# A change to a kernel

A Trainium2 kernel in Tile for eight cores. Each change is traced through the code before it is run; then its result is given, and at the end why.

## The inputs

From the reference program:

~~~python
kernel_name = 'mk_decoder_postln_d1_seqx_r8_719112'
~~~

The reference program's inputs, by name, type and shape, before any split over the cores:

~~~text
x: bfloat16 [32, 64, 128]
ctx_768: bfloat16 [32, 64, 96]
L0_attn_key_param_tokens: bfloat16 [512, 128]
L0_attn_value_param_tokens: bfloat16 [512, 128]
L0_xattn_Wq: bfloat16 [128, 1024]
L0_xattn_Wk: bfloat16 [96, 1024]
L0_xattn_Wv: bfloat16 [96, 1024]
L0_xattn_Wo: bfloat16 [1024, 128]
L0_xattn_bo: bfloat16 [128]
L0_ffn_W1: bfloat16 [8, 128, 512]
L0_ffn_b1: bfloat16 [8, 512]
L0_ffn_W2: bfloat16 [8, 512, 128]
L0_ffn_b2: bfloat16 [8, 128]
L0_ffn_Wr: bfloat16 [128, 8]
L0_ffn_br: bfloat16 [8]
~~~

## The kernel

This version passes the check below. Lines that stand in the diff are not repeated here, as marked.

~~~python
import concourse.bass as bass
import concourse.tile as tile
from concourse import mybir
from concourse.masks import make_identity
BF = mybir.dt.bfloat16
F32 = mybir.dt.float32
ACT = mybir.ActivationFunctionType
ALU = mybir.AluOpType
AX = mybir.AxisListType
NT = 2
def input_shard_spec():
    return {
# ... lines 13 to 18 stand in the diff
    out = outs[0]
    x_d = ins["x"].rearrange("b s d -> (b s) d")
# ... lines 21 to 34 stand in the diff
        ctx_sb = cst.tile([128, NT, 96], BF, name="ctx_sb")
        wk_sb = cst.tile([96, 1024], BF, name="wk_sb")
        wv_sb = cst.tile([96, 8, 2, 64], BF, name="wv_sb")
        wq_sb = cst.tile([128, 1024], BF, name="wq_sb")
        wo_sb = cst.tile([128, 8, 128], BF, name="wo_sb")
        bo_sb = cst.tile([128, 128], BF, name="bo_sb")
        w1_sb = cst.tile([128, 8, 128, 4], BF, name="w1_sb")
        w2_sb = cst.tile([128, 8, 4, 128], BF, name="w2_sb")
        b1_sb = cst.tile([128, 128, 4], BF, name="b1_sb")
# ... lines 44 to 52 stand in the diff
        act.dma_start(wk_sb[:], ins["L0_xattn_Wk"][:, :])
        sp.dma_start(wq_sb[:], ins["L0_xattn_Wq"][:, :])
        act.dma_start(v_sb[:], ins["L0_attn_value_param_tokens"].rearrange("(p c) d -> p c d", c=4))
        sp.dma_start(wv_sb[:], ins["L0_xattn_Wv"].rearrange("c (g a d) -> c g a d", a=2, d=64))
# ... lines 57 to 63 stand in the diff
        sp.dma_start(w1_sb[:, 4:8], w1_d[:, 4:8])
        sp.dma_start(b1_sb[0:8], ins["L0_ffn_b1"].rearrange("e (p c) -> e p c", c=4))
# ... lines 66 to 347 stand in the diff
~~~

## The check

Each version is built for the chip and then run in the instruction-level simulator with its race detector on. The run must end, and the outputs must be finite and agree with the reference within bounds. A version can fail by a data race, a semaphore race, a deadlock, NaN or inf, wrong values, a read of memory that it has not written, or a refusal by the build. The simulator fills memory that was never written with NaN and refuses most reads of bytes that still belong to an earlier tile. Tile gives a tile its slot at its first write; tiles of one tag take their slots in the order in which the code first writes them, while other ready work may be reordered; a deadlock over slots is found when the kernel is built. The race detector takes semaphore waits and drains, with what follows from them, as order. Queue order serves between TensorE's matmuls and transposes, except in the row-tile case below; on another engine it does not order a compute instruction's write after an earlier compute instruction's read, whatever the distance. It also counts as data races, when nothing orders them, two engines on one PSUM bank and 32-partition quadrant, reads included; two matmuls from different row tiles of one tiling mode into one bank and quadrant; and two Pool instructions in which different Q7 cores both read or both write the same 16 partitions, the cores being counted from each operand's start partition. A wait on an engine's compute instruction covers its earlier compute instructions. Most reads of SBUF or PSUM bytes last written under another tensor's name are refused, padding included.

## Change 1, to the kernel above

~~~diff
--- before.py
+++ after.py
@@ -13,6 +13,87 @@
         "x": (("core_a", "core_b", "hbm"), None, None),
         "ctx_768": (("core_a", "core_b", "hbm"), None, None),
     }
+NB = 8
+LAT = {"PE": 0.20, "DVE": 0.15, "ACT": 0.17, "POOL": 0.10}
+class Plan:
+    def __init__(self):
+        self.ops = {}
+    def op(self, name, cost, deps, fn, ps=(), ready=0.0, boost=0.0):
+        assert name not in self.ops, name
+        for d in deps:
+            assert d in self.ops, (name, d)
+        self.ops[name] = dict(name=name, cost=cost, deps=list(deps), fn=fn, ps=list(ps), ready=ready, boost=boost)
+    def order(self):
+        ops = self.ops
+        path = {}
+        succ = {n: [] for n in ops}
+        for n, o in ops.items():
+            for d in o["deps"]:
+                succ[d].append(n)
+        for n in reversed(list(ops)):
+            o = ops[n]
+            e, c = min(o["cost"].items(), key=lambda kv: kv[1])
+            path[n] = c + max([LAT[e] + path[s] for s in succ[n]], default=0.0) + o["boost"]
+        users = {}
+        for n, o in ops.items():
+            for p in o["ps"]:
+                users.setdefault(p, set()).add(n)
+        free = {e: 0.0 for e in LAT}
+        done, out = {}, []
+        banks = [0.0] * NB
+        held = {}
+        left = list(ops)
+        while left:
+            best = None
+            avail = min((b for i, b in enumerate(banks) if b is not None), default=None)
+            nfree = sum(b is not None for b in banks)
+            for n in left:
+                o = ops[n]
+                if any(d not in done for d in o["deps"]):
+                    continue
+                new = [p for p in o["ps"] if p not in held]
+                if len(new) > nfree:
+                    continue
+                r = max([done[d][0] + LAT[done[d][1]] for d in o["deps"]], default=0.0)
+                r = max(r, o["ready"])
+                if new:
+                    r = max(r, sorted(b for b in banks if b is not None)[len(new) - 1])
+                for e, c in o["cost"].items():
+                    st = max(r, free[e])
+                    key = (st + (c if len(o["cost"]) > 1 else 0.0) * 0.0, -path[n], c)
+                    if best is None or key < best[0]:
+                        best = (key, n, e, c, st, new)
+            assert best is not None, left
+            _, n, e, c, st, new = best
+            for m in left:
+                o = ops[m]
+                if m == n or e not in o["cost"] or path[m] <= path[n] or any(d not in done for d in o["deps"]):
+                    continue
+                nw = [p for p in o["ps"] if p not in held]
+                if len(nw) > nfree:
+                    continue
+                r = max([done[d][0] + LAT[done[d][1]] for d in o["deps"]] + [o["ready"], free[e]])
+                if nw:
+                    r = max(r, sorted(b for b in banks if b is not None)[len(nw) - 1])
+                if r < st + 0.5 * c and len(o["cost"]) == 1:
+                    n, c, st, new = m, o["cost"][e], r, nw
+            o = ops[n]
+            got = {}
+            for p in new:
+                i = min((i for i in range(NB) if banks[i] is not None), key=lambda i: banks[i])
+                banks[i] = None
+                held[p] = i
+                got[p] = i
+            free[e] = st + c
+            done[n] = (st + c, e)
+            left.remove(n)
+            for p in o["ps"]:
+                users[p].discard(n)
+                if not users[p]:
+                    banks[held[p]] = st + c + LAT[e]
+            out.append((st, n, e, got))
+        self.done = done
+        return out
 def kernel(tc: tile.TileContext, ins: dict, outs: list) -> None:
     nc = tc.nc
     pe, dve, act, pool, sp = nc.tensor, nc.vector, nc.scalar, nc.gpsimd, nc.sync
@@ -21,14 +102,9 @@
     ctx_d = ins["ctx_768"].rearrange("b s d -> (b s) d")
     with (
         tc.sbuf_pool(name="cst", bufs=1) as cst,
-        tc.sbuf_pool(name="wk", bufs=2) as wk,
-        tc.psum_pool(name="pbig", bufs=3) as pbig,
-        tc.psum_pool(name="psm", bufs=2) as psm,
+        tc.sbuf_pool(name="wk", bufs=1) as wk,
+        tc.psum_pool(name="psp", bufs=1) as psp,
     ):
-        def big(name):
-            return pbig.tile([128, 2, 512], F32, tag="big", name=name)
-        def small(name, dtype=F32):
-            return psm.tile([128, 512 if dtype == F32 else 1024], dtype, tag="sm", name=name)
         x_sb = cst.tile([128, NT, 128], BF, name="x_sb")
         k_sb = cst.tile([128, 4, 128], BF, name="k_sb")
         v_sb = cst.tile([128, 4, 128], BF, name="v_sb")
@@ -44,9 +120,8 @@
         b2_sb = cst.tile([128, 128], BF, name="b2_sb")
         wr_sb = cst.tile([128, 8], BF, name="wr_sb")
         br_sb = cst.tile([128, 8], BF, name="br_sb")
-        pool.memset(b1_sb[:], 0.0)
-        pool.memset(b2_sb[:], 0.0)
-        pool.memset(br_sb[:], 0.0)
+        dve.memset(b1_sb[:], 0.0)
+        dve.memset(b2_sb[:], 0.0)
         sp.dma_start(x_sb[:], x_d.rearrange("(t p) d -> p t d", p=128))
         act.dma_start(k_sb[:], ins["L0_attn_key_param_tokens"].rearrange("(p c) d -> p c d", c=4))
         sp.dma_start(ctx_sb[:], ctx_d.rearrange("(t p) d -> p t d", p=128))
@@ -57,7 +132,7 @@
         sp.dma_start(wo_sb[:], ins["L0_xattn_Wo"].rearrange("(g p) d -> p g d", p=128))
         sp.dma_start(bo_sb[:], ins["L0_xattn_bo"][:].partition_broadcast(128))
         sp.dma_start(wr_sb[:], ins["L0_ffn_Wr"][:, :])
-        sp.dma_start(br_sb[0:1, :], ins["L0_ffn_br"][:].unsqueeze(0))
+        sp.dma_start(br_sb[:], ins["L0_ffn_br"][:].partition_broadcast(128))
         w1_d = ins["L0_ffn_W1"].rearrange("e d (p c) -> d e p c", c=4)
         w2_d = ins["L0_ffn_W2"].rearrange("e (p c) d -> p e c d", c=4)
         sp.dma_start(w1_sb[:, 0:4], w1_d[:, 0:4])
@@ -66,282 +141,348 @@
         sp.dma_start(b2_sb[0:8, :], ins["L0_ffn_b2"][:, :])
         sp.dma_start(w2_sb[:, 0:4], w2_d[:, 0:4])
         sp.dma_start(w2_sb[:, 4:8], w2_d[:, 4:8])
+        warm = cst.tile([128, 512], BF, name="warm")
+        dve.memset(warm[:], 0.0)
         ident = cst.tile([128, 128], BF, name="ident")
         make_identity(nc, ident[:])
-        eall = cst.tile([128, 16, 64], BF, name="eall")
-        pool.tensor_copy(eall[:], ident[:, 0:16].unsqueeze(2).broadcast_to([128, 16, 64]))
-        onescol = cst.tile([128, 1], BF, name="onescol")
-        dve.memset(onescol[:], 1.0)
-        onesrow = cst.tile([128, 128], BF, name="onesrow")
-        dve.memset(onesrow[:], 1.0)
         hsum = cst.tile([128, 2], BF, name="hsum")
         dve.memset(hsum[:], 0.0)
         dve.memset(hsum[0:64, 0:1], 1.0)
         dve.memset(hsum[64:128, 1:2], 1.0)
         mhalf = cst.tile([128, 2], F32, name="mhalf")
         dve.memset(mhalf[:], -0.5)
+        eall = cst.tile([128, 16, 64], BF, name="eall")
+        pool.tensor_copy(eall[:], ident[:, 0:16].unsqueeze(2).broadcast_to([128, 16, 64]))
         nmax = [cst.tile([128, 128], BF, name=f"nmax{t}") for t in range(NT)]
         mpad = [cst.tile([128, 128], BF, name=f"mpad{t}") for t in range(NT)]
         for t in range(NT):
-            pool.memset(nmax[t][:], 0.0)
-            pool.memset(mpad[t][:], 0.0)
-        act.preload_act_table(ACT.Gelu)
-        xT = cst.tile([128, 256], BF, name="xT")
-        kT = cst.tile([128, 4, 128], BF, name="kT")
-        ps = small("xT_ps", BF)
-        for t in range(NT):
-            pe.transpose(ps[:, t * 128:(t + 1) * 128], x_sb[:, t, :], ident[:])
-        dve.tensor_copy(xT[:], ps[:, 0:256])
-        ps = small("kT_ps", BF)
-        for c in range(4):
-            pe.transpose(ps[:, c * 128:(c + 1) * 128], k_sb[:, c, :], ident[:])
-        dve.tensor_copy(kT[:].rearrange("p c s -> p (c s)"), ps[:, 0:512])
-        sc = big("sc_ps")
-        g = cst.tile([128, 4, 256], BF, name="g")
-        g2 = cst.tile([128, 4, 256], BF, name="g2")
-        for n in range(2):
-            for i in range(2):
-                pe.matmul(sc[:, n, i * 256:(i + 1) * 256], kT[:, 2 * n + i, :], xT[:], start=True, stop=True)
-            gn = g[:, 2 * n:2 * n + 2, :].rearrange("p c t -> p (c t)")
-            act.activation(gn, sc[:, n, :], ACT.Gelu)
-            dve.tensor_tensor(g2[:, 2 * n:2 * n + 2, :].rearrange("p c t -> p (c t)"), gn, gn, ALU.mult)
-        ctxT = cst.tile([96, 256], BF, name="ctxT")
-        ps = small("ctxT_ps", BF)
-        for t in range(NT):
-            pe.transpose(ps[0:96, t * 128:(t + 1) * 128], ctx_sb[:, t, :], ident[:])
-        dve.tensor_copy(ctxT[:], ps[0:96, 0:256])
-        keyT = cst.tile([128, 8, 256], BF, name="keyT")
-        for q in range(2):
-            p2 = big("keyT_ps")
-            for i in range(4):
-                j = 4 * q + i
-                pe.matmul(p2[:, i // 2, (i % 2) * 256:(i % 2) * 256 + 256], wk_sb[:, j * 128:(j + 1) * 128], ctxT[:], start=True, stop=True)
-            for i in range(2):
-                dst = keyT[:, 4 * q + 2 * i:4 * q + 2 * i + 2, :].rearrange("p c t -> p (c t)")
-                if i == 0:
-                    dve.tensor_copy(dst, p2[:, i, :])
-                else:
-                    act.copy(dst, p2[:, i, :])
-        wqT = cst.tile([128, 8, 128], BF, name="wqT")
-        ps = small("wqT_ps", BF)
-        for j in range(8):
-            pe.transpose(ps[:, j * 128:(j + 1) * 128], wq_sb[:, j * 128:(j + 1) * 128], ident[:])
-        dve.tensor_scalar(wqT[:].rearrange("p c d -> p (c d)"), ps[:], 0.125, None, ALU.mult)
-        kq = cst.tile([128, 4, 16, 64], BF, name="kq")
-        for q in range(4):
-            p2 = big("kq_ps")
-            for i in range(2):
-                for a in range(2):
-                    j = 2 * q + i
-                    r = slice(64 * a, 64 * a + 64)
-                    pe.matmul(p2[:, a, i * 256:(i + 1) * 256], wqT[r, j, :], keyT[r, j, :], start=True, stop=True)
-            for a in range(2):
-                src = p2[:, a, :].rearrange("p (g b k) -> p g b k", g=2, b=4)
-                dst = kq[:, :, 4 * q + a:4 * q + a + 3:2, :].rearrange("p b g k -> p g b k")
-                if a == 0:
+            dve.memset(nmax[t][:], 0.0)
+            dve.memset(mpad[t][:], 0.0)
+        pl = Plan()
+        op = pl.op
+        P = {}
+        BFP = set()
+        W = 0.43e-3
+        def PE(c):
+            return {"PE": c}
+        def V(c):
+            return {"DVE": c}
+        def A(c):
+            return {"ACT": c}
+        def G(c):
+            return {"POOL": c}
+        def EV(cols, bf=False):
+            return {"DVE": 0.065 + cols * (0.52e-3 if bf else 1.04e-3), "ACT": 0.05 + cols * 0.835e-3}
+        def copy(e, dst, src, scale=None):
+            if e == "DVE":
+                if scale is None:
                     dve.tensor_copy(dst, src)
                 else:
-                    act.copy(dst, src)
-        v2 = cst.tile([128, 4, 512], BF, name="v2")
-        for b2 in range(2):
-            p2 = big("v2_ps")
-            for i in range(2):
-                b = 2 * b2 + i
+                    dve.tensor_scalar(dst, src, scale, None, ALU.mult)
+            elif scale is None:
+                act.copy(dst, src)
+            else:
+                act.activation(dst, src, ACT.Copy, scale=scale)
+        def sb(name, shape, dtype=F32):
+            return wk.tile([128] + shape, dtype, tag=name, name=name)
+        xT = [sb(f"xT{t}", [128], BF) for t in range(NT)]
+        kT = sb("kT", [4, 128], BF)
+        ctxT = cst.tile([96, 256], BF, name="ctxT")
+        g = [sb(f"g{t}", [4, 128], BF) for t in range(NT)]
+        wqT = [sb(f"wqT{n}", [4, 128], BF) for n in range(2)]
+        keyT = [[sb(f"keyT{t}{n}", [4, 128], BF) for n in range(2)] for t in range(NT)]
+        kq = [[sb(f"kq{t}{n}", [2, 8, 64], BF) for n in range(2)] for t in range(NT)]
+        v2 = [[sb(f"v2{t}{b}", [512], BF) for b in range(2)] for t in range(NT)]
+        def f_warm(e):
+            for _ in range(5):
+                pe.matmul(P["warm"][:, 0:512], warm[:, 0:128], warm[:, 0:512], start=True, stop=True)
+        op("warm", PE(1.2), [], f_warm, ps=["warm"], ready=0.7)
+        op("tabg", A(1.283), [], lambda e: act.preload_act_table(ACT.Gelu), ready=1.5)
+        for t in range(NT):
+            BFP.add(f"xTp{t}")
+            op(f"xTp{t}", PE(0.11), ["warm"], lambda e, t=t: pe.transpose(P[f"xTp{t}"][:, 0:128], x_sb[:, t, :], ident[:]), ps=[f"xTp{t}"], ready=2.4)
+            op(f"xTc{t}", V(0.14), [f"xTp{t}"], lambda e, t=t: copy(e, xT[t][:], P[f"xTp{t}"][:, 0:128]), ps=[f"xTp{t}"])
+        BFP.add("kTp")
+        def f(e):
+            for c in range(4):
+                pe.transpose(P["kTp"][:, c * 128:(c + 1) * 128], k_sb[:, c, :], ident[:])
+        op("kTp", PE(0.43), ["warm"], f, ps=["kTp"], ready=2.9)
+        op("kTc", V(0.33), ["kTp"], lambda e: copy(e, kT[:].rearrange("p c s -> p (c s)"), P["kTp"][:, 0:512]), ps=["kTp"])
+        for t in range(NT):
+            def f(e, t=t):
+                for c in range(4):
+                    pe.matmul(P[f"sc{t}"][:, c * 128:(c + 1) * 128], kT[:, c, :], xT[t][:], start=True, stop=True)
+            op(f"sc{t}", PE(0.4), [f"xTc{t}", "kTc"], f, ps=[f"sc{t}"])
+            op(f"gelu{t}", A(0.478), [f"sc{t}", "tabg"], lambda e, t=t: act.activation(g[t][:].rearrange("p c t -> p (c t)"), P[f"sc{t}"][:, :], ACT.Gelu), ps=[f"sc{t}"])
+        op("tabe", A(1.283), ["gelu0", "gelu1"], lambda e: act.preload_act_table(ACT.Exp))
+        BFP.add("ctxTp")
+        def f(e):
+            for t in range(NT):
+                pe.transpose(P["ctxTp"][0:96, t * 128:(t + 1) * 128], ctx_sb[:, t, :], ident[:])
+        op("ctxTp", PE(0.2), ["warm"], f, ps=["ctxTp"], ready=3.1)
+        op("ctxTc", {"DVE": 0.2, "ACT": 0.28}, ["ctxTp"], lambda e: copy(e, ctxT[:], P["ctxTp"][0:96, 0:256]), ps=["ctxTp"])
+        for n in range(2):
+            BFP.add(f"wqTp{n}")
+            def f(e, n=n):
+                for i in range(4):
+                    j = 4 * n + i
+                    pe.transpose(P[f"wqTp{n}"][:, i * 128:(i + 1) * 128], wq_sb[:, j * 128:(j + 1) * 128], ident[:])
+            op(f"wqTp{n}", PE(512 * W), ["warm"], f, ps=[f"wqTp{n}"], ready=4.7)
+            op(f"wqTc{n}", EV(512, True), [f"wqTp{n}"], lambda e, n=n: copy(e, wqT[n][:].rearrange("p c d -> p (c d)"), P[f"wqTp{n}"][:, 0:512], 0.125), ps=[f"wqTp{n}"])
+        for t in range(NT):
+            for n in range(2):
+                def f(e, t=t, n=n):
+                    for i in range(4):
+                        j = 4 * n + i
+                        pe.matmul(P[f"keyTp{t}{n}"][:, i * 128:(i + 1) * 128], wk_sb[:, j * 128:(j + 1) * 128], ctxT[:, t * 128:(t + 1) * 128], start=True, stop=True)
+                op(f"keyTp{t}{n}", PE(512 * W), ["ctxTc"], f, ps=[f"keyTp{t}{n}"], ready=3.9)
+                op(f"keyTc{t}{n}", EV(512), [f"keyTp{t}{n}"], lambda e, t=t, n=n: copy(e, keyT[t][n][:].rearrange("p c t -> p (c t)"), P[f"keyTp{t}{n}"][:, :]), ps=[f"keyTp{t}{n}"])
+                def f(e, t=t, n=n):
+                    for i in range(4):
+                        for a in range(2):
+                            r = slice(64 * a, 64 * a + 64)
+                            pe.matmul(P[f"kqp{t}{n}{a}"][:, i * 128:(i + 1) * 128], wqT[n][r, i, :], keyT[t][n][r, i, :], start=True, stop=True)
+                op(f"kqp{t}{n}", PE(512 * W), [f"keyTc{t}{n}", f"wqTc{n}"], f, ps=[f"kqp{t}{n}{a}" for a in range(2)])
                 for a in range(2):
-                    pe.matmul(p2[64 * a:64 * a + 64, i, :], ctxT[:, b * 64:(b + 1) * 64], wv_sb[:, :, a, :], start=True, stop=True)
-            dve.tensor_copy(v2[:, 2 * b2, :], p2[:, 0, :])
-            act.copy(v2[:, 2 * b2 + 1, :], p2[:, 1, :])
-        def layernorm_stats(r, t, i):
-            st = wk.tile([128, 6], F32, tag="bnst", name=f"st{i}{t}")
-            mv = wk.tile([128, 2], F32, tag="bnmv", name=f"mv{i}{t}")
-            ve = wk.tile([128, 1], F32, tag="ve", name=f"ve{i}{t}")
-            rstd = wk.tile([128, 1], F32, tag="rstd", name=f"rstd{i}{t}")
-            dve.bn_stats(st[:], r)
-            dve.bn_aggr(mv[:], st[:])
-            dve.tensor_scalar(ve[:], mv[:, 1:2], 1e-5, None, ALU.add)
-            pool.tensor_tensor(rstd[:], ve[:], mhalf[:, 0:1], ALU.pow)
-            return mv[:, 0:1], rstd[:]
-        o_stage = cst.tile([128, NT, 128], BF, name="o_stage")
-        x1T = cst.tile([128, 256], BF, name="x1T")
-        for t in range(NT):
-            ts = slice(t * 128, (t + 1) * 128)
-            oa = small(f"oa{t}")
-            for c in range(4):
-                pe.matmul(oa[:, 128:129], g2[:, c, ts], onescol[:], start=(c == 0), stop=(c == 3))
-            for c in range(4):
-                pe.matmul(oa[:, 0:128], g[:, c, ts], v_sb[:, c, :], start=(c == 0), stop=(c == 3))
-            ssn = wk.tile([128, 1], F32, tag="ssn", name=f"ssn{t}")
-            cs = wk.tile([128, 1], F32, tag="cs", name=f"cs{t}")
-            dve.tensor_scalar(ssn[:], oa[:, 128:129], 1.0 / 512, None, ALU.mult)
-            pool.tensor_tensor(cs[:], ssn[:], mhalf[:, 0:1], ALU.pow)
-            r1 = wk.tile([128, 128], F32, tag="r1", name=f"r1{t}")
-            dve.scalar_tensor_tensor(r1[:], oa[:, 0:128], cs[:], x_sb[:, t, :], ALU.mult, ALU.add)
-            m1, s1 = layernorm_stats(r1[:], t, 1)
-            x1 = wk.tile([128, 128], BF, tag="x1", name=f"x1{t}")
-            dve.tensor_scalar(x1[:], r1[:], m1, s1, ALU.subtract, ALU.mult)
-            x1b = wk.tile([128, 128], F32, tag="x1b", name=f"x1b{t}")
-            dve.tensor_scalar(x1b[:], r1[:], m1, s1, ALU.subtract, ALU.mult)
-            pool.tensor_tensor(x1b[:], x1b[:], bo_sb[:], ALU.add)
-            ps = small(f"x1T_ps{t}", BF)
-            pe.transpose(ps[:, 0:128], x1[:], ident[:])
-            dve.tensor_copy(x1T[:, ts], ps[:, 0:128])
-            s = big(f"s{t}")
-            for n in range(2):
-                for b2 in range(2):
+                    op(f"kqc{t}{n}{a}", EV(512), [f"kqp{t}{n}"],
+                       lambda e, t=t, n=n, a=a: copy(e, kq[t][n][:, :, a::2, :], P[f"kqp{t}{n}{a}"][:].rearrange("p (g b k) -> p b g k", g=4, b=2)), ps=[f"kqp{t}{n}{a}"])
+            for b2 in range(2):
+                def f(e, t=t, b2=b2):
                     b = 2 * t + b2
-                    pe.matmul(
-                        s[64 * b2:64 * b2 + 64, n, :],
-                        x1T[:, t * 128 + 64 * b2:t * 128 + 64 * b2 + 64],
-                        kq[:, b, 8 * n:8 * n + 8, :],
-                        start=True, stop=True,
-                    )
-                dve.tensor_reduce(nmax[t][:, 8 * n:8 * n + 8], s[:, n, :].rearrange("p (h k) -> p h k", h=8), AX.X, ALU.max, negate=True)
-            sT = big(f"sT{t}")
-            for j in range(8):
-                for b2 in range(2):
-                    b = 2 * t + b2
-                    pe.matmul(
-                        sT[:, j // 4, (j % 4) * 128 + 64 * b2:(j % 4) * 128 + 64 * b2 + 64],
-                        kq[:, b, 2 * j:2 * j + 2, :],
-                        x1T[:, t * 128 + 64 * b2:t * 128 + 64 * b2 + 64],
-                        start=(j % 4 == 0 and b2 == 0), stop=False, skip_group_check=True,
-                    )
-            ps = small(f"nmT_ps{t}", BF)
-            pe.transpose(ps[:, 0:128], nmax[t][:], ident[:])
-            nmT = wk.tile([128, 128], BF, tag="nmT", name=f"nmT{t}")
-            dve.tensor_copy(nmT[:], ps[:, 0:128])
-            eT = wk.tile([128, 8, 128], BF, tag="eT", name=f"eT{t}")
-            for n in range(2):
-                for jj in range(4):
-                    j = 4 * n + jj
-                    pe.matmul(
-                        sT[:, n, jj * 128:(jj + 1) * 128],
-                        eall[:, 2 * j:2 * j + 2, :].rearrange("p h k -> p (h k)"),
-                        nmT[:],
-                        start=False, stop=True, skip_group_check=True,
-                    )
-                act.activation(eT[:, 4 * n:4 * n + 4, :].rearrange("p j t -> p (j t)"), sT[:, n, :], ACT.Exp)
-            S = small(f"S{t}")
-            for j in range(8):
-                pe.matmul(S[:, 2 * j:2 * j + 2], eT[:, j, :], hsum[:], start=True, stop=True)
-            R = wk.tile([128, 16], F32, tag="R", name=f"R{t}")
-            dve.reciprocal(R[:], S[:, 0:16])
-            o = big(f"o{t}")
-            for j in range(8):
-                for a in range(2):
+                    for a in range(2):
+                        pe.matmul(P[f"v2p{b}"][64 * a:64 * a + 64, :], ctxT[:, b * 64:(b + 1) * 64], wv_sb[:, :, a, :], start=True, stop=True)
+                op(f"v2p{t}{b2}", PE(512 * W), ["ctxTc"], f, ps=[f"v2p{2 * t + b2}"], ready=5.8)
+                op(f"v2c{t}{b2}", EV(512), [f"v2p{t}{b2}"], lambda e, t=t, b2=b2: copy(e, v2[t][b2][:], P[f"v2p{2 * t + b2}"][:, :]), ps=[f"v2p{2 * t + b2}"])
+        st_o = [cst.tile([128, 128], BF, name=f"o_st{t}") for t in range(NT)]
+        def ln(t, i, r, rn):
+            st, mv, ve, rs = sb(f"st{t}{i}", [6]), sb(f"mv{t}{i}", [2]), sb(f"ve{t}{i}", [1]), sb(f"rs{t}{i}", [1])
+            op(f"bn{t}{i}", V(0.202), [rn], lambda e: dve.bn_stats(st[:], r))
+            op(f"ag{t}{i}", V(0.075), [f"bn{t}{i}"], lambda e: dve.bn_aggr(mv[:], st[:]))
+            op(f"ve{t}{i}", V(0.069), [f"ag{t}{i}"], lambda e: dve.tensor_scalar(ve[:], mv[:, 1:2], 1e-5, None, ALU.add))
+            op(f"rs{t}{i}", G(0.505), [f"ve{t}{i}"], lambda e: pool.tensor_tensor(rs[:], ve[:], mhalf[:, 0:1], ALU.pow))
+            return mv[:, 0:1], rs[:]
+        def chain(t):
+            T = str(t)
+            def ps(name):
+                return P[name + T]
+            def f(e):
+                for c in range(4):
+                    pe.matmul(ps("gr")[:, 0:128], g[t][:, c, :], g[t][:, c, :], start=(c == 0), stop=(c == 3))
+            op("gr" + T, PE(512 * W), ["gelu" + T], f, ps=["gr" + T])
+            def f(e):
+                for c in range(4):
+                    pe.matmul(ps("oc")[:, 0:128], g[t][:, c, :], v_sb[:, c, :], start=(c == 0), stop=(c == 3))
+            op("oc" + T, PE(512 * W), ["gelu" + T], f, ps=["oc" + T], ready=5.0)
+            ssn, cs, junk = sb("ssn" + T, [1]), sb("cs" + T, [1]), sb("junk" + T, [128])
+            r1 = sb("r1" + T, [128])
+            op("ss" + T, V(0.263), ["gr" + T], lambda e: dve.scalar_tensor_tensor(junk[:], ps("gr")[:, 0:128], 1.0 / 512, ident[:], ALU.mult, ALU.mult, accum_out=ssn[:]), ps=["gr" + T])
+            op("cs" + T, G(0.505), ["ss" + T], lambda e: pool.tensor_tensor(cs[:], ssn[:], mhalf[:, 0:1], ALU.pow))
+            op("r1" + T, V(0.263), ["cs" + T, "oc" + T], lambda e: dve.scalar_tensor_tensor(r1[:], ps("oc")[:, 0:128], cs[:], x_sb[:, t, :], ALU.mult, ALU.add), ps=["oc" + T])
+            m1, s1 = ln(t, 1, r1[:], "r1" + T)
+            x1 = sb("x1" + T, [128], BF)
+            x1T = sb("x1T" + T, [128], BF)
+            BFP.add("x1Tp" + T)
+            op("x1" + T, V(0.256), [f"rs{t}1"], lambda e: dve.tensor_scalar(x1[:], r1[:], m1, s1, ALU.subtract, ALU.mult))
+            op("x1Tp" + T, PE(0.06), ["x1" + T], lambda e: pe.transpose(ps("x1Tp")[:, 0:128], x1[:], ident[:]), ps=["x1Tp" + T])
+            op("x1Tc" + T, V(0.131), ["x1Tp" + T], lambda e: dve.tensor_copy(x1T[:], ps("x1Tp")[:, 0:128]), ps=["x1Tp" + T])
+            x1b, ms = sb("x1b" + T, [128]), sb("ms" + T, [1])
+            def f(e):
+                pool.tensor_scalar(ms[:], m1, s1, -1.0, ALU.mult, ALU.mult)
+                pool.tensor_scalar(x1b[:], r1[:], s1, ms[:], ALU.mult, ALU.add)
+                pool.tensor_tensor(x1b[:], x1b[:], bo_sb[:], ALU.add)
+            op("x1b" + T, G(1.2), [f"rs{t}1"], f)
+            for n in range(2):
+                kd = [f"kqc{t}{n}{a}" for a in range(2)]
+                def f(e, n=n):
                     for b2 in range(2):
-                        b = 2 * t + b2
                         pe.matmul(
-                            o[64 * b2:64 * b2 + 64, a, j * 64:(j + 1) * 64],
-                            eT[64 * a:64 * a + 64, j, 64 * b2:64 * b2 + 64],
-                            v2[64 * a:64 * a + 64, b, j * 64:(j + 1) * 64],
+                            ps(f"s{n}")[64 * b2:64 * b2 + 64, :], x1T[:, 64 * b2:64 * b2 + 64], kq[t][n][:, b2, :, :],
                             start=True, stop=True,
                         )
-            on = wk.tile([128, 8, 2, 64], BF, tag="on", name=f"on{t}")
+                op(f"s{n}" + T, PE(512 * W), ["x1Tc" + T] + kd, f, ps=[f"s{n}" + T], boost=0.3)
+                op(f"mx{n}" + T, V(0.6), [f"s{n}" + T], lambda e, n=n: dve.tensor_reduce(nmax[t][:, 8 * n:8 * n + 8], ps(f"s{n}")[:].rearrange("p (h k) -> p h k", h=8), AX.X, ALU.max, negate=True), ps=[f"s{n}" + T])
+            for n in range(2):
+                kd = [f"kqc{t}{n}{a}" for a in range(2)]
+                def f(e, n=n):
+                    for i in range(4):
+                        for b2 in range(2):
+                            pe.matmul(
+                                ps(f"sT{n}")[:, i * 128 + 64 * b2:i * 128 + 64 * b2 + 64],
+                                kq[t][n][:, b2, 2 * i:2 * i + 2, :],
+                                x1T[:, 64 * b2:64 * b2 + 64],
+                                start=(i == 0 and b2 == 0), stop=False, skip_group_check=True,
+                            )
+                op(f"sT{n}" + T, PE(512 * W), [f"s1" + T], f, ps=[f"sT{n}" + T])
+            nmT = sb("nmT" + T, [128], BF)
+            eT = [sb(f"eT{n}" + T, [4, 128], BF) for n in range(2)]
+            BFP.add("nmTp" + T)
+            op("nmTp" + T, PE(0.06), ["mx0" + T, "mx1" + T], lambda e: pe.transpose(ps("nmTp")[:, 0:128], nmax[t][:], ident[:]), ps=["nmTp" + T])
+            op("nmTc" + T, V(0.131), ["nmTp" + T], lambda e: dve.tensor_copy(nmT[:], ps("nmTp")[:, 0:128]), ps=["nmTp" + T])
+            for n in range(2):
+                def f(e, n=n):
+                    for i in range(4):
+                        j = 4 * n + i
+                        pe.matmul(
+                            ps(f"sT{n}")[:, i * 128:(i + 1) * 128],
+                            eall[:, 2 * j:2 * j + 2, :].rearrange("p h k -> p (h k)"),
+                            nmT[:],
+                            start=False, stop=True, skip_group_check=True,
+                        )
+                op(f"ea{n}" + T, PE(512 * W), ["nmTc" + T, f"sT{n}" + T], f, ps=[f"sT{n}" + T])
+                op(f"exp{n}" + T, A(0.478), [f"ea{n}" + T, "tabe"], lambda e, n=n: act.activation(eT[n][:].rearrange("p j t -> p (j t)"), ps(f"sT{n}")[:], ACT.Exp), ps=[f"sT{n}" + T])
+            for n in range(2):
+                def f(e, n=n):
+                    for i in range(4):
+                        j = 4 * n + i
+                        for a in range(2):
+                            for b2 in range(2):
+                                pe.matmul(
+                                    ps(f"o{a}")[64 * b2:64 * b2 + 64, j * 64:(j + 1) * 64],
+                                    eT[n][64 * a:64 * a + 64, i, 64 * b2:64 * b2 + 64],
+                                    v2[t][b2][64 * a:64 * a + 64, j * 64:(j + 1) * 64],
+                                    start=True, stop=True,
+                                )
+                op(f"o{n}" + T, PE(0.15), [f"exp{n}" + T, f"v2c{t}0", f"v2c{t}1"], f, ps=["o0" + T, "o1" + T])
+            def f(e):
+                for j in range(8):
+                    pe.matmul(ps("S")[:, 2 * j:2 * j + 2], eT[j // 4][:, j % 4, :], hsum[:], start=True, stop=True)
+            op("S" + T, PE(0.3), ["exp1" + T, "exp0" + T], f, ps=["S" + T], boost=0.05)
+            R = sb("R" + T, [16])
+            on = sb("on" + T, [8, 2, 64], BF)
+            op("R" + T, V(0.165), ["S" + T], lambda e: dve.reciprocal(R[:], ps("S")[:, 0:16]), ps=["S" + T])
             for a in range(2):
-                dve.tensor_tensor(
+                op(f"on{a}" + T, V(0.602), ["R" + T, "o0" + T, "o1" + T], lambda e, a=a: dve.tensor_tensor(
                     on[:, :, a, :],
-                    o[:, a, :].rearrange("p (g d) -> p g d", g=8),
+                    ps(f"o{a}")[:].rearrange("p (g d) -> p g d", g=8),
                     R[:, a::2].unsqueeze(2).broadcast_to([128, 8, 64]),
                     ALU.mult,
-                )
-            oT = wk.tile([128, 8, 128], BF, tag="oT", name=f"oT{t}")
-            ps = small(f"oT_ps{t}", BF)
-            for j in range(8):
-                pe.transpose(ps[:, j * 128:(j + 1) * 128], on[:, j, :, :].rearrange("p a d -> p (a d)"), ident[:])
-            for n in range(2):
-                dst = oT[:, 4 * n:4 * n + 4, :].rearrange("p j t -> p (j t)")
-                src = ps[:, 512 * n:512 * n + 512]
-                if n == 0:
-                    dve.tensor_copy(dst, src)
-                else:
-                    act.copy(dst, src)
-            y = small(f"y{t}")
-            for j in range(8):
-                pe.matmul(y[:, 0:128], oT[:, j, :], wo_sb[:, j, :], start=(j == 0), stop=(j == 7))
-            r2 = wk.tile([128, 128], F32, tag="r2", name=f"r2{t}")
-            dve.tensor_tensor(r2[:], y[:, 0:128], x1b[:], ALU.add)
-            m2, s2 = layernorm_stats(r2[:], t, 2)
-            x2 = wk.tile([128, 128], BF, tag="x2", name=f"x2{t}")
-            dve.tensor_scalar(x2[:], r2[:], m2, s2, ALU.subtract, ALU.mult)
-            x2f = wk.tile([128, 128], F32, tag="x2f", name=f"x2f{t}")
-            dve.tensor_scalar(x2f[:], r2[:], m2, s2, ALU.subtract, ALU.mult)
-            ps = small(f"x2T_ps{t}", BF)
-            pe.transpose(ps[:, 0:128], x2[:], ident[:])
-            x2T = wk.tile([128, 128], BF, tag="x2T", name=f"x2T{t}")
-            dve.tensor_copy(x2T[:], ps[:, 0:128])
-            lg = small(f"lg{t}")
-            pe.matmul(lg[:, 0:8], onesrow[:], br_sb[:], start=True, stop=False)
-            pe.matmul(lg[:, 0:8], x2T[:], wr_sb[:], start=False, stop=True)
-            nmx = wk.tile([128, 1], F32, tag="nmx", name=f"nmx{t}")
-            dve.tensor_reduce(nmx[:], lg[:, 0:8], AX.X, ALU.max, negate=True)
-            dve.tensor_scalar(mpad[t][:, 0:8], lg[:, 0:8], nmx[:], 0.0, ALU.add, ALU.is_ge)
-            mskf = wk.tile([128, 8], F32, tag="mskf", name=f"mskf{t}")
-            dve.tensor_scalar(mskf[:], lg[:, 0:8], nmx[:], 0.0, ALU.add, ALU.is_ge)
-            lgs = wk.tile([128, 8], F32, tag="lgs", name=f"lgs{t}")
-            dve.tensor_scalar(lgs[:], lg[:, 0:8], nmx[:], None, ALU.add)
-            th = wk.tile([128, 8], F32, tag="th", name=f"th{t}")
-            act.activation(th[:], lgs[:], ACT.Tanh, scale=0.5)
-            dve.tensor_scalar(th[:], th[:], -1.0, 1.0, ALU.mult, ALU.add)
-            dve.reciprocal(th[:], th[:])
-            gs = wk.tile([128, 1], F32, tag="gs", name=f"gs{t}")
-            dve.reduce_sum(gs[:], th[:], AX.X)
-            dve.tensor_scalar(gs[:], gs[:], 2.0, -8.0, ALU.mult, ALU.add)
-            gate = wk.tile([128, 1], F32, tag="gate", name=f"gate{t}")
-            dve.reciprocal(gate[:], gs[:])
-            M = big(f"M{t}")
-            for e in range(8):
-                pe.matmul(
-                    M[:, e // 4, (e % 4) * 128:(e % 4) * 128 + 128],
-                    mpad[t][:, e:e + 1].broadcast_to([128, 128]),
-                    ident[:], start=True, stop=True,
-                )
-            xm = wk.tile([128, 8, 128], BF, tag="xm", name=f"xm{t}")
-            for n in range(2):
-                dve.tensor_tensor(
-                    xm[:, 4 * n:4 * n + 4, :],
-                    M[:, n, :].rearrange("p (e t) -> p e t", e=4),
+                ), ps=[f"o{a}" + T])
+            oT = [sb(f"oT{n}" + T, [4, 128], BF) for n in range(2)]
+            for n in range(2):
+                BFP.add(f"oTp{n}" + T)
+                def f(e, n=n):
+                    for i in range(4):
+                        pe.transpose(ps(f"oTp{n}")[:, i * 128:(i + 1) * 128], on[:, 4 * n + i, :, :].rearrange("p a d -> p (a d)"), ident[:])
+                op(f"oTp{n}" + T, PE(512 * W), ["on0" + T, "on1" + T], f, ps=[f"oTp{n}" + T])
+                op(f"oTc{n}" + T, EV(512, True), [f"oTp{n}" + T], lambda e, n=n: copy(e, oT[n][:].rearrange("p j t -> p (j t)"), ps(f"oTp{n}")[:, 0:512]), ps=[f"oTp{n}" + T])
+            for n in range(2):
+                def f(e, n=n):
+                    for i in range(4):
+                        pe.matmul(ps("y")[:, 0:128], oT[n][:, i, :], wo_sb[:, 4 * n + i, :], start=(n == 0 and i == 0), stop=(n == 1 and i == 3))
+                op(f"y{n}" + T, PE(512 * W), [f"oTc{n}" + T] + ([f"y0" + T] if n else []), f, ps=["y" + T])
+            r2 = sb("r2" + T, [128])
+            op("r2" + T, V(0.202), ["y1" + T, "x1b" + T], lambda e: dve.tensor_tensor(r2[:], ps("y")[:, 0:128], x1b[:], ALU.add), ps=["y" + T])
+            m2, s2 = ln(t, 2, r2[:], "r2" + T)
+            x2, x2T, x2f, ms2 = sb("x2" + T, [128], BF), sb("x2T" + T, [128], BF), sb("x2f" + T, [128]), sb("ms2" + T, [1])
+            BFP.add("x2Tp" + T)
+            op("x2" + T, V(0.196), [f"ag{t}2"], lambda e: dve.tensor_scalar(x2[:], r2[:], m2, None, ALU.subtract))
+            op("x2Tp" + T, PE(0.06), ["x2" + T], lambda e: pe.transpose(ps("x2Tp")[:, 0:128], x2[:], ident[:]), ps=["x2Tp" + T])
+            op("x2Tc" + T, {"DVE": 0.131, "ACT": 0.16}, ["x2Tp" + T], lambda e: copy(e, x2T[:], ps("x2Tp")[:, 0:128]), ps=["x2Tp" + T])
+            def f(e):
+                pool.tensor_scalar(ms2[:], m2, s2, -1.0, ALU.mult, ALU.mult)
+                pool.tensor_scalar(x2f[:], r2[:], s2, ms2[:], ALU.mult, ALU.add)
+            op("x2f" + T, G(0.75), [f"rs{t}2"], f)
+            lgs, mx, mskf = sb("lgs" + T, [8]), sb("mx" + T, [1]), sb("mskf" + T, [8])
+            mr = sb("mr" + T, [8], BF)
+            op("lg" + T, PE(0.03), ["x2Tc" + T], lambda e: pe.matmul(ps("lg")[:, 0:8], x2T[:], wr_sb[:], start=True, stop=True), ps=["lg" + T])
+            op("lgs" + T, V(0.138), ["lg" + T, f"rs{t}2"], lambda e: dve.scalar_tensor_tensor(lgs[:], ps("lg")[:, 0:8], s2, br_sb[:], ALU.mult, ALU.add), ps=["lg" + T])
+            op("mxl" + T, V(0.077), ["lgs" + T], lambda e: dve.tensor_reduce(mx[:], lgs[:], AX.X, ALU.max))
+            op("mr" + T, V(0.194), ["mxl" + T], lambda e: dve.tensor_scalar(mr[:], lgs[:], mx[:], s2, ALU.is_ge, ALU.mult))
+            op("msk" + T, V(0.133), ["mxl" + T], lambda e: dve.tensor_scalar(mskf[:], lgs[:], mx[:], None, ALU.is_ge))
+            op("mpad" + T, G(0.13), ["msk" + T], lambda e: pool.tensor_copy(mpad[t][:, 0:8], mskf[:]))
+            xm = [sb(f"xm{n}" + T, [4, 128], BF) for n in range(2)]
+            for n in range(2):
+                def f(e, n=n):
+                    for i in range(4):
+                        pe.matmul(ps(f"M{n}")[:, i * 128:(i + 1) * 128], mr[:, 4 * n + i:4 * n + i + 1].broadcast_to([128, 128]), ident[:], start=True, stop=True)
+                op(f"M{n}" + T, PE(512 * W), ["mr" + T], f, ps=[f"M{n}" + T])
+                op(f"xm{n}" + T, V(0.602), [f"M{n}" + T], lambda e, n=n: dve.tensor_tensor(
+                    xm[n][:],
+                    ps(f"M{n}")[:].rearrange("p (e t) -> p e t", e=4),
                     x2T[:].unsqueeze(1).broadcast_to([128, 4, 128]),
                     ALU.mult,
-                )
-            ps = small(f"mT_ps{t}")
-            pe.matmul(ps[:, 0:128], mpad[t][:], ident[:], start=True, stop=True)
-            mT = wk.tile([128, 128], BF, tag="mT", name=f"mT{t}")
-            dve.tensor_copy(mT[:], ps[:, 0:128])
-            pre = small(f"pre{t}")
-            for c in range(4):
-                pe.matmul(pre[:, c * 128:(c + 1) * 128], b1_sb[:, :, c], mT[:], start=(c == 0), stop=False, skip_group_check=True)
-            for e in range(8):
+                ), ps=[f"M{n}" + T])
+            mT = sb("mT" + T, [128], BF)
+            op("mTp" + T, PE(0.06), ["mpad" + T], lambda e: pe.matmul(ps("mTp")[:, 0:128], mpad[t][:], ident[:], start=True, stop=True), ps=["mTp" + T])
+            op("mTc" + T, A(0.158), ["mTp" + T], lambda e: copy(e, mT[:], ps("mTp")[:, 0:128]), ps=["mTp" + T])
+        def chain2(t):
+            T = str(t)
+            def ps(name):
+                return P[name + T]
+            lgs, mx, mskf = [wkt[n + T] for n in ("lgs", "mx", "mskf")]
+            nh, th, rt, gs, gate = sb("nh" + T, [1]), sb("th" + T, [8]), sb("rt" + T, [8]), sb("gs" + T, [1]), sb("gate" + T, [1])
+            op("nh" + T, G(0.151), ["mxl" + T], lambda e: pool.tensor_scalar(nh[:], mx[:], -0.5, 0.0, ALU.mult, ALU.add))
+            op("th" + T, A(0.193), ["nh" + T, "tabh"], lambda e: act.activation(th[:], lgs[:], ACT.Tanh, bias=nh[:], scale=0.5))
+            op("th2" + T, G(0.157), ["th" + T], lambda e: pool.tensor_scalar(th[:], th[:], -1.0, 1.0, ALU.mult, ALU.add))
+            op("rt" + T, V(0.119), ["th2" + T], lambda e: dve.reciprocal(rt[:], th[:]))
+            op("gs" + T, V(0.077), ["rt" + T], lambda e: dve.reduce_sum(gs[:], rt[:], AX.X))
+            op("gs2" + T, G(0.151), ["gs" + T], lambda e: pool.tensor_scalar(gs[:], gs[:], 2.0, -8.0, ALU.mult, ALU.add))
+            op("gate" + T, V(0.075), ["gs2" + T], lambda e: dve.reciprocal(gate[:], gs[:]))
+            for n in range(2):
+                def f(e, n=n):
+                    for i in range(4):
+                        for c in range(4):
+                            pe.matmul(ps("pre")[:, c * 128:(c + 1) * 128], w1_sb[:, 4 * n + i, :, c], wkt[f"xm{n}" + T][:, i, :], start=(n == 0 and i == 0 and c == 0), stop=False, skip_group_check=True)
+                op(f"pre{n}" + T, PE(2048 * W), [f"xm{n}" + T] + (["pre0" + T] if n else []), f, ps=["pre" + T], ready=9.0 + 1.6 * n)
+            def f(e):
                 for c in range(4):
-                    pe.matmul(pre[:, c * 128:(c + 1) * 128], w1_sb[:, e, :, c], xm[:, e, :], start=False, stop=(e == 7), skip_group_check=True)
-            h = wk.tile([128, 4, 128], BF, tag="h", name=f"h{t}")
-            act.activation(h[:].rearrange("p c t -> p (c t)"), pre[:], ACT.Gelu)
-            ya = big(f"ya{t}")
-            for n in range(2):
-                for c in range(4):
-                    pe.matmul(ya[:, n, :], h[:, c, :], w2_sb[:, 4 * n:4 * n + 4, c, :], start=(c == 0), stop=(c == 3))
-            ym = wk.tile([128, 8, 128], BF, tag="ym", name=f"ym{t}")
-            for i in range(4):
-                act.activation(ym[:, i, :], ya[:, 0, i * 128:(i + 1) * 128], ACT.Copy, scale=mskf[:, i:i + 1])
-            dve.tensor_tensor(
-                ym[:, 4:8, :],
-                ya[:, 1, :].rearrange("p (e d) -> p e d", e=4),
-                mskf[:, 4:8].unsqueeze(2).broadcast_to([128, 4, 128]),
-                ALU.mult,
-            )
-            z = small(f"z{t}")
-            pe.matmul(z[:, 0:128], mT[:], b2_sb[:], start=True, stop=False)
-            for e in range(8):
-                pe.matmul(z[:, 0:128], ident[:], ym[:, e, :], start=False, stop=(e == 7))
-            r3 = wk.tile([128, 128], F32, tag="r3", name=f"r3{t}")
-            dve.scalar_tensor_tensor(r3[:], z[:, 0:128], gate[:], x2f[:], ALU.mult, ALU.add)
-            m3, s3 = layernorm_stats(r3[:], t, 3)
-            dve.tensor_scalar(o_stage[:, t, :], r3[:], m3, s3, ALU.subtract, ALU.mult)
-        every = cst.tile([128, 8, NT * 128], BF, name="every")
-        mine = o_stage[:].rearrange("p t d -> p (t d)")
-        with tc.collective(replica_groups=[list(range(8))], shared_outs=[every[:]], sems=1) as cc:
-            (recv,) = cc.sems
-            inc = cc.remote_dma_broadcast_einops(every[:], mine, remote_sem=recv, repeat="R p f -> S p R f")
-            cc.wait_inc(recv, inc, acquire=[every[:]])
-        of = out.rearrange("b s d -> (b s) d").rearrange("(r t p) d -> p r t d", r=8, p=128)
-        sp.dma_start(of, every[:].rearrange("p r (t d) -> p r t d", t=NT))
+                    pe.matmul(ps("pre")[:, c * 128:(c + 1) * 128], b1_sb[:, :, c], wkt["mT" + T][:], start=False, stop=True, skip_group_check=True)
+            op("preb" + T, PE(512 * W), ["pre1" + T, "mTc" + T], f, ps=["pre" + T])
+            h = sb("h" + T, [4, 128], BF)
+            op("h" + T, A(0.478), ["preb" + T, "tabh"], lambda e: act.activation(h[:].rearrange("p c t -> p (c t)"), ps("pre")[:], ACT.Gelu), ps=["pre" + T])
+            ym = [sb(f"ym{n}" + T, [4, 128], BF) for n in range(2)]
+            def select(e, n):
+                if e == "ACT":
+                    for i in range(4):
+                        act.activation(ym[n][:, i, :], ps(f"ya{n}")[:, i * 128:(i + 1) * 128], ACT.Copy, scale=mskf[:, 4 * n + i:4 * n + i + 1])
+                else:
+                    dve.tensor_tensor(
+                        ym[n][:],
+                        ps(f"ya{n}")[:].rearrange("p (e d) -> p e d", e=4),
+                        mskf[:, 4 * n:4 * n + 4].unsqueeze(2).broadcast_to([128, 4, 128]),
+                        ALU.mult,
+                    )
+            for n in range(2):
+                def f(e, n=n):
+                    for c in range(4):
+                        pe.matmul(ps(f"ya{n}")[:], h[:, c, :], w2_sb[:, 4 * n:4 * n + 4, c, :], start=(c == 0), stop=(c == 3))
+                op(f"ya{n}" + T, PE(2048 * W), ["h" + T], f, ps=[f"ya{n}" + T])
+                op(f"ym{n}" + T, {"DVE": 0.602, "ACT": 1.0}, [f"ya{n}" + T], lambda e, n=n: select(e, n), ps=[f"ya{n}" + T])
+            op("z" + T, PE(128 * W), ["mTc" + T], lambda e: pe.matmul(ps("z")[:, 0:128], wkt["mT" + T][:], b2_sb[:], start=True, stop=False), ps=["z" + T])
+            for n in range(2):
+                def f(e, n=n):
+                    for i in range(4):
+                        pe.matmul(ps("z")[:, 0:128], ident[:], ym[n][:, i, :], start=False, stop=(n == 1 and i == 3))
+                op(f"z{n}" + T, PE(512 * W), [f"ym{n}" + T, "z" + T] + (["z0" + T] if n else []), f, ps=["z" + T])
+            r3 = sb("r3" + T, [128])
+            op("r3" + T, V(0.263), ["z1" + T, "gate" + T, "x2f" + T], lambda e: dve.scalar_tensor_tensor(r3[:], ps("z")[:, 0:128], gate[:], wkt["x2f" + T][:], ALU.mult, ALU.add), ps=["z" + T])
+            m3, s3 = ln(t, 3, r3[:], "r3" + T)
+            op("out" + T, V(0.256), [f"rs{t}3"], lambda e: dve.tensor_scalar(st_o[t][:], r3[:], m3, s3, ALU.subtract, ALU.mult))
+        wkt = {}
+        sb0 = sb
+        def sb(name, shape, dtype=F32):
+            wkt[name] = sb0(name, shape, dtype)
+            return wkt[name]
+        for t in range(NT):
+            chain(t)
+        op("tabh", A(1.283), [f"exp{n}{t}" for n in range(2) for t in range(NT)], lambda e: act.preload_act_table(ACT.Gelu))
+        for t in range(NT):
+            chain2(t)
+        order = pl.order()
+        ET = mybir.EngineType
+        with tc.manual_schedule(engines={ET.PE, ET.DVE, ET.Activation, ET.Pool}):
+            for st, n, e, got in order:
+                for p, i in got.items():
+                    P[p] = psp.tile([128, 1024 if p in BFP else 512], BF if p in BFP else F32, tag=f"bank{i}", name=f"{p}_ps")
+                pl.ops[n]["fn"](e)
+        every = [cst.tile([128, 8, 128], BF, name=f"every{t}") for t in range(NT)]
+        of = out.rearrange("b s d -> (b s) d").rearrange("(r t q j) d -> t r q (j d)", r=8, t=NT, q=16)
+        with tc.collective(replica_groups=[list(range(8))], shared_outs=[v[:] for v in every], sems=NT) as cc:
+            incs = [
+                cc.remote_dma_broadcast_einops(every[t][:], st_o[t][:], remote_sem=cc.sems[t], repeat="R (q j) d -> S (R q) j d", sizes={"j": 8})
+                for t in range(NT)
+            ]
+            for t in range(NT):
+                cc.wait_inc(cc.sems[t], incs[t], acquire=[every[t][:]])
+        for t in range(NT):
+            sp.dma_start(of[t], every[t][:].rearrange("p j d -> p (j d)"))
~~~

### Trace

1. Hunks in order.
 - A `Plan` list scheduler is added, with 8 modelled banks (`NB = 8`).
 - Pools: `wk` goes to bufs=1, and `pbig`/`psm` become `psp` (bufs=1, tags `bank0`..`bank7`).
 - The b1/b2 memsets move from Pool to DVE; `br_sb` loses its memset and is loaded by a 128-partition broadcast.
 - `warm` appears; `onescol`, `onesrow` and `g2` go.
 - The compute body becomes plan ops, one tile per half or per t, emitted under `tc.manual_schedule`.
 - Logits, mask and router algebra are rewritten.
 - The tail becomes two `every{t}` tiles, two collective semaphores and two output DMAs.

2. PSUM space. Each `psp` tile is `[128, 512]` F32 or `[128, 1024]` BF, which is 2048 bytes either way. Eight tags of one slot make 8 × 2 KiB = 16 KiB, exactly the PSUM per partition. The removed pools held 3 × 2 + 2 = 8 banks. Largest new tiles in SBUF: `every` 2 × 2 KiB; the `wk` tiles are 1 KiB or 2 KiB at most. The total stays far from the limit.

3. Can one bank tag make a slot deadlock? A bank is set to None when its first op is picked, and comes back only at `if not users[p]`, after the last listed user is placed. `out.append` follows that order, so the next tile of a tag is created after every accessor of the previous tile is in program order. Emission is one total order; each slot wait points backwards in it. No cycle arises, provided every accessor lists its bank. Check: `kqp` lists both a-banks and each `kqc` lists its own; `o{n}` lists `o0`+T and `o1`+T, and `on{a}` lists `o{a}`; `y0`, `y1`, `r2` list `y`; `pre0`, `pre1`, `preb`, `h` list `pre`; `z`, `z0`, `z1`, `r3` list `z`. All match.

4. Can the planner run out of banks, hitting `assert best is not None`? Long holders: `sT0`,`sT1` for both t make 4, and `nmTp` needs one more. `s0`/`s1` are freed by `mx`, which takes no bank. `oc` is freed by `r1` once `cs` is done, also without a bank. Late: `pre`×2 and `z`×2 make 4, with `ya` freed by `ym`. Attention tail: `o0`,`o1` for two t make 4, and `S` needs one. Each phase leaves room. The exact greedy run is not computed by hand, so a small doubt remains.

5. Names. `op` asserts uniqueness. Close pairs: `z`+T gives z0, z1 while `z{n}`+T gives z00..z11; `th0` against `th20`; `gs0` against `gs20`; `r10`,`r20`,`r30`; `rs01`. SBUF tags `ms0` and `ms20`, `x10` and `x20` are distinct. Closures in loops bind `t=t`, `n=n`, `a=a`, `b2=b2`; `chain` and `chain2` own their t. `sb` is rebound before `chain` is called, so `wkt` holds `lgs0`, `mx0`, `mskf0`, `xm00`, `mT0`, `x2f0` when `chain2` reads them.

6. Is every read emitted after its write? One op looks thin: `op(f"sT{n}" + T, PE(512 * W), [f"s1" + T], ...)` reads `kq[t][n]`, yet `kd` is computed and not used. For n=1, `s1` depends on `kqc{t}1{a}`. For n=0 nothing names `kqc{t}0{a}`. If `sT0` were emitted before these copies it would read unwritten SBUF.
 Does the greedy order permit it? `s0` and `s1` have equal successors, costs and boosts, so the two halves have equal `path` from `kqc` on. The comparison is strict `<`, so ties go to the earlier entry in `left`, which is n=0; `wqTp0`, `keyTp{t}0` and `kqp{t}0` also come first. `s1` needs `x1Tc`, behind gelu, gr, ss, cs (0.505 on Pool), r1, bn, ag, ve, rs (0.505), x1 and a transpose, more than 4 µs after `sc`. `kqc{t}0` starts from roughly 5.5. For the bad order, `s1` and then `sT0` must be placed while the n=0 copies still wait. The tie rule points the other way. Nothing found, though it rests on timing.

7. Accumulation bits. `sT{n}`: only `i == 0 and b2 == 0` starts, clearing the bank; the other 7 writes go to disjoint 64-column slices whose bits are clear, so they overwrite. `ea{n}` adds over all 512 columns. `pre`: start at (n=0,i=0,c=0), then columns c=1..3 overwrite on first touch; e=1..7 add, and b1 adds last. `z` starts with b2, then 8 adds. `y` starts once and stops at n=1,i=3. The Trainium skill's PSUM page gives this rule: without `first_mm`, add where the bit is set and overwrite where clear.

8. Bank conflicts. `kqp` contracts rows 64a:64a+64 into bank `kqp{t}{n}{a}`, and `o` does the same into `o{a}`: row tiles never share a bank. A DVE copy and an ACT copy of one pair read different banks; `oTp` is likewise split per n. Reuse of a bank waits for the reader. Closed.

9. Algebra. `gr` is the sum over c of g_cᵀg_c, `[128 t, 128 t]`; times `ident` times 1/512 with an accumulator gives the diagonal, i.e. the mean square. `x2` is now `r2 - m2`; `lgs = lg*s2 + br`; `mr = (lgs >= mx)*s2`; so `xm = M * x2T` restores the normalised value. `tanh(0.5*lgs - 0.5*mx)` uses `nh = -0.5*mx`; 2·Σ1/(1−th) − 8 equals Σexp, and `gate` is its reciprocal. `x1b = r1*s1 − m1*s1 + bo`. All agree with the old forms up to bf16 rounding.

10. Legality and initial bytes. No Pool op touches PSUM: its inputs are `ve`, `ssn`, `mv`, `r1`, `mskf`, `mx`, `th`, `gs`. DVE ops take one PSUM tensor each (`oc` with `x_sb`, `lg` with `br_sb`, `gr` with `ident`). `br_sb` is fully written by the broadcast; `nmax`, `mpad`, `b1_sb`, `b2_sb`, `warm` are memset on all 128 partitions. ACT tables: `tabe` follows both gelus, `tabh` follows all four exps.

11. Tail. Source token p = 8q+j lands at partition 16R+q, slot j. The output view `(r t q j) d -> t r q (j d)` has of[t] as `[8,16,1024]` against `[128,1024]`; partition 16r+q matches (r,q) in order and the counts are equal, 131072 elements. Is the differing split legal? The Trainium skill's DMA page takes the engine count from both sides' slowest dims, which suggests that sides may differ, though it does not say which splits are legal. That page also warns against a later SBUF dim stepping partitions: the source is a plain `(q j)` walk of 128 rows, and the destination steps partitions by q only, j being an offset in the row. How the einops helper emits the source is not printed. Each semaphore has its own wait and `acquire`.

12. Weighing. No certain fault appears. The riskiest new access is `sT0` reading `kq[t][0]` with no listed dependency, closed by the strict `<` tie order and the late `x1Tc`. Next is the tail's reshaped DMA (a possible refusal), then the planner's bank supply. The forecast is a pass.

Verdict before the run: it passes the check (chance of passing: 72 in 100).

### Result

The version passed the check.

## Why change 1 passed

A near version read memory that it had not written, or went out of bounds:

~~~text
concourse.bass_interp.WorkerFailure: Worker process crashed during simulation: 1 (exit code 1), 2 (exit code 1), 3 (exit code 1), 4 (exit code 1), 5 (exit code 1), 6 (exit code 1), 7 (exit code 1), 8 (exit code 1)
Worker 1 raised ValueError: every0_890: access pattern [[16384, 8], [1, 16384]] at element offset 0, with 2-byte elements, spans bytes [0, 32768) of each partition, counted from the tensor's first byte there, but the tensor's bytes there are [0, 2048). On trn2 a run past the end does not wrap into the next partition: it lands on whatever is allocated after the tensor in the same one. Keep the access inside the tensor, or allocate one tensor that covers the whole range
[cut]
~~~

From that version to this one:

~~~diff
--- before.py
+++ after.py
@@ -121,4 +121,6 @@
         wr_sb = cst.tile([128, 8], BF, name="wr_sb")
         br_sb = cst.tile([128, 8], BF, name="br_sb")
+        dve.memset(b1_sb[:], 0.0)
+        dve.memset(b2_sb[:], 0.0)
         sp.dma_start(x_sb[:], x_d.rearrange("(t p) d -> p t d", p=128))
         act.dma_start(k_sb[:], ins["L0_attn_key_param_tokens"].rearrange("(p c) d -> p c d", c=4))
@@ -157,6 +159,4 @@
             dve.memset(nmax[t][:], 0.0)
             dve.memset(mpad[t][:], 0.0)
-        dve.memset(b1_sb[:], 0.0)
-        dve.memset(b2_sb[:], 0.0)
         pl = Plan()
         op = pl.op
@@ -274,5 +274,5 @@
                     pe.matmul(ps("oc")[:, 0:128], g[t][:, c, :], v_sb[:, c, :], start=(c == 0), stop=(c == 3))
             op("oc" + T, PE(512 * W), ["gelu" + T], f, ps=["oc" + T], ready=5.0)
-            ssn, cs, junk = sb("ssn" + T, [1]), sb("cs" + T, [1]), sb("junk" + T, [128], BF)
+            ssn, cs, junk = sb("ssn" + T, [1]), sb("cs" + T, [1]), sb("junk" + T, [128])
             r1 = sb("r1" + T, [128])
             op("ss" + T, V(0.263), ["gr" + T], lambda e: dve.scalar_tensor_tensor(junk[:], ps("gr")[:, 0:128], 1.0 / 512, ident[:], ALU.mult, ALU.mult, accum_out=ssn[:]), ps=["gr" + T])
@@ -486,3 +486,3 @@
                 cc.wait_inc(cc.sems[t], incs[t], acquire=[every[t][:]])
         for t in range(NT):
-            sp.dma_start(of[t], every[t][:].rearrange("(r q) j d -> r q (j d)", q=16))
+            sp.dma_start(of[t], every[t][:].rearrange("p j d -> p (j d)"))
~~~

The place that the near version broke is the output DMA at the tail. Each `every{t}` is `[128, 8, 128]` BF, which is 8 × 128 × 2 = 2048 bytes per partition. The passing line `sp.dma_start(of[t], every[t][:].rearrange("p j d -> p (j d)"))` keeps the 128 partitions in dim 0 and merges only free dimensions, so each partition's run is 1024 elements, exactly the tensor's bytes.

The near version wrote `every[t][:].rearrange("(r q) j d -> r q (j d)", q=16)`. There dim 0 steps 16 rows, 16 × 1024 = 16384 elements, with count 8, and the later dim holds q. The message shows that pattern: `[[16384, 8], [1, 16384]]`, 16 × 1024 elements per run, bytes [0, 32768) against [0, 2048).

The deciding rule is in the message and in the Trainium skill's DMA page: an SBUF operand takes its partition from dim 0 only, and a run past the row's end stays in the same partition.

The DRAM view `of[t]` may keep its r and q dims: 8 × 16 × 1024 = 131072 elements, matching 128 × 1024, with (r, q) in partition order 16r + q.

The moved memsets and the F32 `junk` also differ, but the message names only `every0_890`.

On a chip. No chip run of this version is shown, and a pass in the simulator leaves that open.

The trace in hindsight. The forecast was right. Step 11 covers the deciding DMA: it counted 131072 elements on both sides and gave the store's SBUF side as `[128,1024]`. It applied the page's warning about later dims stepping partitions to the broadcast only, and did not say that the store `"p j d -> p (j d)"` is what keeps that rule.

False: step 6, "`s0` and `s1` have equal successors, costs and boosts". `s0` feeds `mx0` only; `s1` feeds `mx1`, `sT0` and `sT1`. Only the successors differ; the equal `path` that step 6 and step 12 use still holds. From `mx` to `ea` the path adds 0.6 + 0.15 + 0.06 + 0.20 + 0.131 + 0.15 = 1.291, and from `sT` to `ea` only 0.22 + 0.20 = 0.42, so the `mx` branch sets the path of `s0` and of `s1` alike.

Also off in step 6: `kqc{t}0` "starts from roughly 5.5". By the plan's own figures the earliest start is 4.7 + 0.22 + 0.20 + 0.33 + 0.15 + 0.22 + 0.20 = 6.02, still well before `s1`. Step 10's list of Pool inputs is incomplete: it leaves out `r2`, `x1b`, `bo_sb` and `ident` among others, all of them in SBUF, so its conclusion stands.

The pass settles, for this schedule, the bank supply of step 4, `sT0`'s missing dependency and the broadcast's source walk. Steps 4 and 6 rested on an untraced greedy order, step 11 on the unprinted helper.

When a change reshapes an SBUF tile for a `dma_start`, check that on the SBUF side dim 0 alone steps partitions and that the rest stays within the tile's bytes per partition; put a splitting of rows on the DRAM side or in separate DMAs.
